# Self-attention, cross-attention and a routed low-rank expert layer with LayerNorms

A Trainium2 kernel in raw Bass, and a series of changes to it. Each change is traced through the code, then its result is given.

The kernel runs three phases, `self_attention`, `cross_attention` and `experts`, each as one program per engine, over 8 batches of 128 tokens and 512 features. Many products are formed from high and low `F32R` parts and summed in eight PSUM banks; `acc` keeps the residual rows of all batches in SBUF. In the first and last phase `steps` pipelines the batches: step `t` starts batch `t`, continues batch `t - 1` and finishes batch `t - 2`, with `par` choosing between paired buffers. Each engine issues its own instructions in order, and within a phase every dependency between engines, and between instructions of the Vector or Pool engine, rests on a semaphore increment attached to the producer, or to a later instruction of its engine, and a `wait_ge` in front of the consumer.

## The inputs

The reference program's inputs, by name, type and shape:

~~~text
x: float32 [8, 128, 512]
ctx_4096: float32 [8, 128, 512]
mask_BxSxS2_bk0: bool [8, 128, 128]
L0_attn_Wq: float32 [512, 512]
L0_attn_Wk: float32 [128, 512]
L0_attn_Wv: float32 [128, 512]
L0_attn_Wo: float32 [512, 512]
L0_xattn_position_bias: float32 [32, 128, 128]
L0_xattn_ln_weight: float32 [512]
L0_xattn_w_q: float32 [4096, 512]
L0_xattn_w_k: float32 [4096, 512]
L0_xattn_w_v: float32 [4096, 512]
L0_xattn_w_out: float32 [512, 4096]
L0_ffn_W_base: float32 [512, 512]
L0_ffn_b_base: float32 [512]
L0_ffn_lora_A: float32 [16, 8, 512]
L0_ffn_lora_B: float32 [16, 512, 8]
L0_ffn_router_W: float32 [16, 512]
L0_ffn_router_b: float32 [16]
L0_ffn_domain_prior: float32 [16]
L0_ffn_active: int32 [4]
~~~

## The kernel

This version passes the check below. Parts that the changes do not touch are left out, as marked.

~~~python
from contextlib import ExitStack
import numpy as np
import concourse.bass as bass
from concourse import mybir
ALU = mybir.AluOpType
ACT = mybir.ActivationFunctionType
AX_X = mybir.AxisListType.X
F32 = mybir.dt.float32
F32R = mybir.dt.float32r
I32 = mybir.dt.int32
U8 = mybir.dt.uint8
P = 128
B, T, D = 8, 128, 512
KC = D // P
H1, G1, DH1 = 32, 8, 16
R1 = H1 // G1
KV1 = G1 * DH1
STK = 4 * DH1
H2, DH2 = 32, 128
HG = 2
NG = H2 // HG
HALF = B // 2
TILES = 2 * HG
E, RK, EA = 16, 8, 4
LN_EPS = 1e-5
PRIOR_EPS = 1e-12
SCALING = 2.0
MASKED = -1.0e30
FLOOR = -1.0e29
PARTS = ((0, 0), (0, 1), (1, 0))
def gate(nc, spare):
    nc.vector.memset(spare, 0.0)
class Chain:
    def __init__(self, eng, sem, start):
        self.eng, self.sem, self.start, self.n = eng, sem, start, 0
    def link(self, ins):
        self.n += 1
        ins.then_inc(self.sem, 1)
        self.eng.wait_ge(self.sem, self.start + self.n)
def build(nc, a):
    out_d = a["out"].rearrange("b t d -> (b t) d")
    with ExitStack() as whole:
        def sb(ctx, name, shape, dt=F32):
            return ctx.enter_context(nc.sbuf_tensor(name, shape, dt))
        def sem(name):
            return whole.enter_context(nc.semaphore(name))
        banks = [whole.enter_context(nc.psum_tensor(f"bank{i}", [P, 512], F32)) for i in range(8)]
        xnT = [sb(whole, f"xnT_{s}", [P, KC, B * T], F32R) for s in ("hi", "lo")]
        acc = sb(whole, "acc", [P, B, D])
        stage = sb(whole, "stage", [P, KC * B * T])
        ident = sb(whole, "ident", [P, P])
        spare = sb(whole, "spare", [P, 4])
        s_stage = self_attention(nc, a, whole, sb, sem, banks, xnT, acc, stage, ident, spare)
        s_experts_in = cross_attention(nc, a, whole, sb, sem, banks, xnT, acc, stage, s_stage, ident, spare)
        experts(nc, a, whole, sb, sem, banks, acc, stage, s_experts_in, ident, spare, out_d)
def f32(ap):
    return ap.bitcast(F32)
def at_least(eng, sem, value):
    if not isinstance(value, int) or value > 0:
        eng.wait_ge(sem, value)
def live(b):
    return not isinstance(b, int) or 0 <= b < B
def steps(eng, step):
    step(0, 0)
    step(1, 1)
    with eng.Fori(1, B // 2) as pair:
        step(2 * pair, 0)
        step(2 * pair + 1, 1)
    step(B, 0)
    step(B + 1, 1)
def self_attention(nc, a, whole, sb, sem, banks, xnT, acc, stage, ident, spare):
    with ExitStack() as ctx:
        NW = D + 2 * KV1 + D
        w_raw = [sb(ctx, f"w1_raw{i}", [P, NW]) for i in range(2)]
        w = [sb(ctx, f"w1_{s}", [P, KC, NW], F32R) for s in ("hi", "lo")]
        xT_raw = sb(ctx, "xT_raw", [P, KC, T])
        xT = [sb(ctx, f"xT_{s}", [P, KC, T], F32R) for s in ("hi", "lo")]
        rope = sb(ctx, "rope", [P, 4, DH1])
        causal = sb(ctx, "causal", [P, T])
        lnw = sb(ctx, "lnw", [P, D])
        minus_half = sb(ctx, "minus_half", [P, 1])
        eps = sb(ctx, "eps", [P, 1])
        rot_a = sb(ctx, "rot_a", [P, D + KV1])
        rot_b = sb(ctx, "rot_b", [P, D + KV1])
        rot = sb(ctx, "rot", [P, D + KV1])
        q3 = sb(ctx, "q3", [P, H1, STK])
        k3 = sb(ctx, "k3", [P, G1, 2, STK])
        q3T = sb(ctx, "q3T", [P, 2, H1 // 2, T], F32R)
# ... lines 89 to 97 left out
        y = sb(ctx, "y1", [P, D])
        x1 = sb(ctx, "x1", [P, D])
        xn = sb(ctx, "xn", [P, D])
        st = sb(ctx, "st1", [P, 6])
# ... lines 102 to 107 left out
        HB = H1 // 2
# ... lines 109 to 128 left out
        def _(sp):
            for c in range(KC):
                if c >= 2:
                    sp.wait_ge(s_wlo, c - 1)
                sp.dma_start(w_raw[c % 2][:], a["w1"][c]).then_inc(s_w[c % 2], 16)
                if c == 0:
                    sp.dma_start(xT_raw[:], a["xT"][0]).then_inc(s_x, 16)
                if c == 1:
                    sp.dma_start(ident[:], a["ident"]).then_inc(s_const, 16)
                    sp.dma_start(rope[:], a["rope"]).then_inc(s_const, 16)
                    sp.dma_start(causal[:], a["causal"]).then_inc(s_const, 16)
                    sp.dma_start(lnw[:], a["lnw"].partition_broadcast(P)).then_inc(s_const, 16)
            with sp.Fori(1, B) as b:
                sp.wait_ge(s_xlo, b)
                sp.dma_start(xT_raw[:], a["xT"][bass.ds(b, 1)].rearrange("b p c t -> p (b c) t")).then_inc(s_x, 16)
        @block.gpsimd
        def _(pool):
            nc.gpsimd.memset(minus_half[:], -0.5)
            nc.gpsimd.memset(eps[:], LN_EPS)
            nc.gpsimd.memset(v1[:], 1.0)
            nc.gpsimd.memset(q3[:], 0.0)
            nc.gpsimd.memset(k3[:], 0.0)
            nc.gpsimd.memset(f32(k3T[:]), 0.0).then_inc(s_fill, 1)
            pool.wait_ge(s_fill, 1)
            nc.gpsimd.dma_start(acc[:], a["x"]).then_inc(s_res, 16)
            nc.gpsimd.dma_start(stage[:], a["cT"]).then_inc(s_stage, 16)
            def step(t, par):
                for j in range(G1):
                    if live(t - 1):
                        n = (t - 1) * G1 + j
                        pool.wait_ge(s_mx, n + 1)
                        nc.gpsimd.tensor_tensor(sm[:, j % 2], sm[:, j % 2],
                                                mx[:, j % 2].rearrange("p (r one) -> p r one", one=1)
                                                .broadcast_to([P, R1, T]), ALU.subtract).then_inc(s_sub, 1)
                    if j == 0 and live(t):
                        pool.wait_ge(s_xhi, t + 1)
                        nc.gpsimd.tensor_tensor(xT[1][:], xT_raw[:], f32(xT[0][:]), ALU.subtract).then_inc(s_xlo, 1)
                    if j == 3 and live(t):
                        pool.wait_ge(s_rk, t + 1)
                        at_least(pool, s_k3lo, t)
                        nc.gpsimd.tensor_tensor(rot[:], rot_a[:], rot_b[:], ALU.add).then_inc(s_rot, 1)
                    if j == 4 and live(t - 2):
                        link = Chain(pool, c_pool, 4 * (t - 2))
                        pool.wait_ge(s_mv, t - 1)
                        link.link(nc.gpsimd.tensor_tensor(cols[:, 0:1], mv[:, 1:2], eps[:], ALU.add))
                        link.link(nc.gpsimd.tensor_tensor(cols[:, 0:1], cols[:, 0:1], minus_half[:], ALU.pow))
                        link.link(nc.gpsimd.tensor_tensor(cols[:, 1:2], cols[:, 0:1], cols[:, 0:1], ALU.mult))
                        nc.gpsimd.tensor_tensor(cols[:, 1:2], cols[:, 1:2], mv[:, 1:2], ALU.mult).then_inc(c_pool, 1)
                        assert link.n == 3
                        pool.wait_ge(c_pool, 4 * (t - 2) + 4)
                        nc.gpsimd.tensor_tensor(cols[:, 2:3], cols[:, 1:2], eps[:], ALU.add)\
                            .then_inc(s_r, 1)
                        pool.wait_ge(s_r, 2 * (t - 2) + 1)
                        nc.gpsimd.tensor_tensor(cols[:, 3:4], cols[:, 2:3], minus_half[:], ALU.pow).then_inc(s_r, 1)
                    if j == 5 and live(t):
                        pool.wait_ge(s_hi3, t + 1)
                        nc.gpsimd.tensor_tensor(q3[:, :, 2 * DH1:3 * DH1],
                                                rot[:, 0:D].rearrange("p (h d) -> p h d", d=DH1),
                                                q3[:, :, 0:DH1], ALU.subtract).then_inc(s_q3lo, 1)
                    if j == 5 and live(t - 2):
                        pool.wait_ge(s_x1, t - 1)
                        nc.gpsimd.tensor_tensor(acc[:, bass.ds(t - 2, 1), :].rearrange("p b d -> p (b d)"), x1[:],
                                                x1[:], ALU.add).then_inc(s_acc, 1)
            steps(pool, step)
        @block.scalar
        def _(act):
            for c in range(KC):
                act.wait_ge(s_w[c % 2], 16 * (c // 2) + 16)
                nc.scalar.copy(w[0][:, c], w_raw[c % 2][:]).then_inc(s_whi, 1)
            act.wait_ge(s_fill, 1)
            def step(t, par):
                for j in range(G1):
                    b, i, n = tile(t, j, 1)
                    if live(b):
                        act.wait_ge(s_sub, n + 1)
                        at_least(act, s_pt, n - 1)
                        nc.scalar.activation(pr[:, i % 2], sm[:, i % 2], ACT.Exp).then_inc(s_p, 1)
                    b, i, n = tile(t, j, 2)
                    if live(b):
                        act.wait_ge(s_pt, n + 1)
                        at_least(act, s_pv, n - 1)
                        nc.scalar.copy(prT[:, i % 2], PT[:].rearrange("p (r t) -> p r t", r=R1)).then_inc(s_ptc, 1)
                    if j == 0 and live(t):
                        act.wait_ge(s_x, 16 * t + 16)
                        at_least(act, s_kv, t)
                        nc.scalar.copy(xT[0][:], xT_raw[:]).then_inc(s_xhi, 1)
                    if j == 2 and live(t - 2):
                        act.wait_ge(s_onT, t - 1)
                        nc.scalar.copy(onT[0][:], TA[:].rearrange("p (c t) -> p c t", c=KC)).then_inc(s_onhi, 1)
                    if j == 4 and live(t):
                        act.wait_ge(s_rot, t + 1)
                        nc.scalar.copy(q3[:, :, 0:2 * DH1].bitcast(F32R).rearrange("p h (two d) -> p h two d", two=2),
                                       rot[:, 0:D].rearrange("p (h one d) -> p h one d", one=1, d=DH1)
                                       .broadcast_to([P, H1, 2, DH1]))
                        nc.scalar.copy(k3[:, :, 0, 0:DH1].bitcast(F32R),
                                       rot[:, D:D + KV1].rearrange("p (g d) -> p g d", d=DH1)).then_inc(s_hi3, 1)
                    if j == 6 and live(t - 2):
                        act.wait_ge(s_xnT, t - 1)
                        nc.scalar.copy(xnT[0][:, :, bass.ds((t - 2) * T, T)],
                                       KVB[:].rearrange("p (c t) -> p c t", c=KC)).then_inc(s_xnhi, 1)
                    if j >= 6 and live(t):
                        for m in (range(2) if j == 6 else range(2, 6)):
                            act.wait_ge(s_t3, 6 * t + m + 1)
                            src = tb[m % 2][:].rearrange("p (h t) -> p h t", h=4)
                            if m < 4:
                                nc.scalar.copy(q3T[:, par, 4 * m:4 * m + 4, :], src).then_inc(s_q3T, 1)
                                continue
                            g = slice(4 * (m - 4), 4 * (m - 4) + 4)
                            nc.scalar.copy(k3T[0:STK, par, g, 0:T], src[0:STK])
                            nc.scalar.copy(k3T[STK:P, par, g, T:2 * T], src[STK:P]).then_inc(s_k3T, 1)
            steps(act, step)
        @block.vector
        def _(dve):
# ... lines 242 to 246 left out
            def turn(ps, lo, n, tab):
# ... lines 248 to 251 left out
                def table(i, x, y):
                    return rope[:, tab + i:tab + i + 1, x:y].broadcast_to([P, nh, y - x])
                nc.vector.tensor_tensor(ra, src, table(0, 0, DH1), ALU.mult)
                nc.vector.tensor_tensor(rb[:, :, 0:half], src[:, :, half:DH1], table(1, 0, half), ALU.mult)
                return nc.vector.tensor_tensor(rb[:, :, half:DH1], src[:, :, 0:half], table(1, half, DH1), ALU.mult)
            def normalise(b, i):
                o = o_bank[i][:, 0:HB * (DH1 + 1)].rearrange("p (h d) -> p h d", d=DH1 + 1)
                hs = slice(i * HB, (i + 1) * HB)
                dve.wait_ge(s_pv, G1 * b + (i + 1) * G1 // 2)
                nc.vector.reciprocal(rs[:, hs], o[:, :, DH1]).then_inc(s_rs, 1)
                dve.wait_ge(s_rs, 2 * b + i + 1)
                at_least(dve, s_onT, b)
                nc.vector.tensor_tensor(on[:, hs, :], o[:, :, 0:DH1],
                                        rs[:, hs].rearrange("p (h one) -> p h one", one=1)
                                        .broadcast_to([P, HB, DH1]), ALU.mult).then_inc(s_on, 1)
            def step(t, par):
                for j in range(G1):
                    if live(t - 1):
                        n = (t - 1) * G1 + j
                        dve.wait_ge(s_s, n + 1)
                        at_least(dve, s_p, n - 1)
                        gate(nc, spare[:, j % 2:j % 2 + 1])
                        for r in range(R1):
                            ins = nc.vector.tensor_tensor_reduce(
                                sm[:, j % 2, r], s_bank[j % 2][:, r * T:(r + 1) * T], causal[:], 1.0, MASKED,
                                ALU.add, ALU.max, mx[:, j % 2, r:r + 1])
                        ins.then_inc(s_mx, 1)
                    if j == 1 and live(t - 2):
# ... lines 280 to 287 left out
                    if j == 3 and live(t):
                        dve.wait_ge(s_kv, t + 1)
                        turn(KVB, D, KV1, 2).then_inc(s_rk, 1)
                        nc.vector.tensor_copy(v1[:, par, :, 0:DH1],
                                              KVB[:, KV1:2 * KV1].rearrange("p (g d) -> p g d", d=DH1))\
                            .then_inc(s_v1, 1)
                    if j == 4 and live(t - 2):
                        dve.wait_ge(s_wout, t - 1)
                        at_least(dve, s_res, 16)
                        nc.vector.tensor_tensor(y[:], QB[:], acc[:, bass.ds(t - 2, 1), :].rearrange("p b d -> p (b d)"),
                                                ALU.add).then_inc(s_y, 1)
                        dve.wait_ge(s_y, t - 1)
                        nc.vector.bn_stats(st[:], y[:]).then_inc(s_bn, 1)
                        dve.wait_ge(s_bn, t - 1)
                        gate(nc, spare[:, 2:3])
                        nc.vector.bn_aggr(mv[:], st[:]).then_inc(s_mv, 1)
                    if j == 5 and live(t):
                        dve.wait_ge(s_hi3, t + 1)
                        nc.vector.tensor_copy(k3[:, :, 0, 2 * DH1:3 * DH1], k3[:, :, 0, 0:DH1])
                        nc.vector.tensor_tensor(k3[:, :, 0, DH1:2 * DH1],
                                                rot[:, D:D + KV1].rearrange("p (g d) -> p g d", d=DH1),
# ... lines 309 to 311 left out
                    if j == 5 and live(t - 2):
                        dve.wait_ge(s_r, 2 * (t - 1))
                        nc.vector.tensor_scalar(x1[:], y[:], mv[:, 0:1], cols[:, 0:1], ALU.subtract, ALU.mult)\
                            .then_inc(s_x1, 1)
                        dve.wait_ge(s_x1, t - 1)
                        nc.vector.scalar_tensor_tensor(out=xn[:], in0=x1[:], scalar=cols[:, 3:4], in1=lnw[:],
                                                       op0=ALU.mult, op1=ALU.mult).then_inc(s_xn, 1)
                    if j == 6 and live(t - 1):
                        normalise(t - 1, 0)
                    if j == 7 and live(t - 2):
                        dve.wait_ge(s_xnhi, t - 1)
                        nc.vector.tensor_tensor(xnT[1][:, :, bass.ds((t - 2) * T, T)],
                                                KVB[:].rearrange("p (c t) -> p c t", c=KC),
                                                f32(xnT[0][:, :, bass.ds((t - 2) * T, T)]), ALU.subtract)\
                            .then_inc(s_xnlo, 1)
            steps(dve, step)
        @block.tensor
        def _(pe):
# ... lines 330 to 335 left out
            def x_times(bank, lo, n):
                return product(nc, bank[:, 0:n], [[(xT[p][:, c, :], w[q][:, c, lo:lo + n]) for c in range(KC)]
                                                  for p, q in PARTS])
            def stacks(t, m):
# ... lines 340 to 344 left out
                if m == 1 and live(t - 2):
                    pe.wait_ge(s_y, t - 1)
                if m >= 2:
                    pe.wait_ge(s_q3T, 4 * t + m - 1)
# ... lines 349 to 351 left out
            def step(t, par):
                for j in range(G1):
                    if live(t - 1):
                        n = (t - 1) * G1 + j
                        if j == 0:
                            pe.wait_ge(s_q3T, 4 * t)
                            pe.wait_ge(s_k3T, 2 * t)
                        at_least(pe, s_mx, n - 1)
                        for k in range(2):
                            ins = nc.tensor.matmul(s_bank[j % 2][:, 2 * k * T:2 * (k + 1) * T],
                                                   q3T[:, 1 - par, 2 * j + k, :], k3T[:, 1 - par, j, :],
                                                   start=True, stop=True)
                        ins.then_inc(s_s, 1)
                    b, i, n = tile(t, j, 2)
                    if live(b):
                        pe.wait_ge(s_p, n + 1)
                        four(PT, [pr[:, i % 2, r] for r in range(R1)]).then_inc(s_pt, 1)
                    if j == 1 and live(t):
                        pe.wait_ge(s_xlo, t + 1)
                        x_times(QB, 0, D).then_inc(s_q, 1)
                    if j == 2 and live(t):
                        at_least(pe, s_xnlo, t - 2)
                        x_times(KVB, D, 2 * KV1).then_inc(s_kv, 1)
                    if j == 2 and live(t - 2):
                        pe.wait_ge(s_on, 2 * (t - 1))
                        four(TA, [on[:, 8 * c:8 * c + 8, :].rearrange("p h d -> p (h d)") for c in range(KC)])\
                            .then_inc(s_onT, 1)
                    if j == 3 and live(t - 2):
                        pe.wait_ge(s_onlo, t - 1)
# ... lines 381 to 414 left out
def cross_attention(nc, a, whole, sb, sem, banks, xnT, acc, stage, s_stage, ident, spare):
    with ExitStack() as ctx:
# ... lines 417 to 438 left out
        S = banks[0:2]
        PQ, PK, PT, PO = banks[2:6]
        PX = banks[6:8]
# ... lines 442 to 458 left out
        DVE_CHAIN = 3
# ... lines 460 to 472 left out
        def _(sp):
            def load_qk(i, g):
                sp.dma_start(qk_raw[i][:], one(a["wqk"], g)[:, :, i].rearrange("g p q c j -> p (g q) c j"))\
                    .then_inc(s_qk_in[i], 16)
            def load_v(g):
                sp.dma_start(v_raw[:], one(a["wv"], g).rearrange("g p c j -> p (g c) j")).then_inc(s_v_in, 16)
            def load_o(g):
                sp.dma_start(o_raw[:], one(a["wo"], g).rearrange("g p i n -> p (g i) n")).then_inc(s_o_in, 16)
            def load_bias(g):
                sp.dma_start(bias[:], one(a["bias"], g).rearrange("g p i k -> p (g i) k")).then_inc(s_bias_in, 16)
            load_qk(0, 0)
            load_v(0)
            load_qk(1, 0)
            sp.dma_start(mask8[:], a["mask"]).then_inc(s_mask_in, 16)
            load_bias(0)
            load_o(0)
            sp.wait_ge(s_clo, KC)
            at = 0
            for name in EXPERT_INPUTS:
                n = a[name].shape[1]
                sp.dma_start(stage[:, at:at + n], a[name]).then_inc(s_experts_in, 16)
                at += n
            with sp.Fori(0, NG - 1) as g:
                sp.wait_ge(s_wv, g + 1)
                load_v(g + 1)
                sp.wait_ge(s_wqk[0], g + 1)
                load_qk(0, g + 1)
                sp.wait_ge(s_wqk[1], g + 1)
                load_qk(1, g + 1)
                sp.wait_ge(s_wo, g + 1)
                load_o(g + 1)
                sp.wait_ge(s_bm, TILES * g + TILES)
                load_bias(g + 1)
        @block.gpsimd
        def _(pool):
            def bias_mask(g, s, first):
                n = TILES * g + s
                if s == 0:
                    pool.wait_ge(s_bias_in, 16 * g + 16)
                if not first or s >= 2:
                    pool.wait_ge(s_nm, n - 1)
                nc.gpsimd.tensor_tensor(bm[:, s % 2], mask[:, HALF * (s // HG):HALF * (s // HG + 1), :],
                                        bias[:, s % HG:s % HG + 1, :].broadcast_to([P, HALF, T]), ALU.add)\
                    .then_inc(s_bm, 1)
            pool.wait_ge(s_mask, 1)
            for s in range(TILES):
                bias_mask(0, s, True)
            with pool.Fori(1, NG) as g:
                for s in range(TILES):
                    bias_mask(g, s, False)
# ... lines 523 to 567 left out
            def step(g, first, last):
                for s in range(TILES):
                    n = TILES * g + s
                    if s == 2:
                        if not last:
                            hi_v(g + 1)
                        hi_o(g, first)
                        if not last:
                            hi_qk(0, g + 1)
                    if s == 3 and not last:
                        hi_qk(1, g + 1)
                    exps(n, s, first)
                    if not (last and s == TILES - 1):
                        copy_qk(n + 1, s + 1)
                    prev = not (first and s == 0)
                    if prev:
                        copy_prT(n - 1, first and s == 1)
                    b = (HALF + 2 * s) % B
                    has_v = not (last and s >= 2)
                    used = (None if first else TILES * g) if s < 2 else TILES * g + 2
                    if has_v:
                        copy_v(2 * n + HALF, b, used)
                    if prev:
                        at_hi(n - 1, (s - 1) % TILES, old_out(g, s, first))
                    if has_v:
                        copy_v(2 * n + HALF + 1, b + 1, used)
                if last:
                    n = TILES * NG
                    copy_prT(n - 1, False)
                    at_hi(n - 1, TILES - 1, B * (NG - 1))
# ... lines 598 to 608 left out
        def _(dve):
            def lo(parts, raw, s_h, s_done, count):
                dve.wait_ge(s_h, count)
                nc.vector.tensor_tensor(parts[1][:], raw[:], f32(parts[0][:]), ALU.subtract).then_inc(s_done, 1)
            def masked_scores(n, s, first, link):
                dve.wait_ge(s_s, n + 1)
                dve.wait_ge(s_bm, n + 1)
                if not first or s >= 2:
                    dve.wait_ge(s_e, n - 1)
                gate(nc, spare[:, s % 2:s % 2 + 1])
                for k in range(HALF):
                    ins = nc.vector.tensor_tensor_reduce(sm[:, s % 2, k], S[s % 2][:, k * T:(k + 1) * T],
                                                         bm[:, s % 2, k], 1.0, FLOOR, ALU.add, ALU.max,
                                                         mx[:, s % 2, k:k + 1])
                link.link(ins)
                nc.vector.tensor_scalar(nmx[:, s % 2], mx[:, s % 2], -1.0, None, ALU.mult).then_inc(s_nm, 1)
            def normalise(n, s, link):
                dve.wait_ge(s_e, n + 1)
                link.link(nc.vector.tensor_scalar(rsum[:, s % 2], sums[:, s % 2], 0.5, None, ALU.max))
                link.link(nc.vector.reciprocal(rsum[:, s % 2], rsum[:, s % 2]))
                nc.vector.tensor_tensor(pr[:, s % 2], pr[:, s % 2],
                                        rsum[:, s % 2].rearrange("p (b one) -> p b one", one=1)
                                        .broadcast_to([P, HALF, T]), ALU.mult).then_inc(s_p, 1)
            def at_lo(n, s):
                dve.wait_ge(s_ah, n + 1)
                nc.vector.tensor_tensor(at[1][:, s // HG, s % HG], PO[:], f32(at[0][:, s // HG, s % HG]),
                                        ALU.subtract).then_inc(s_al, 1)
            def accumulate(n, j, b):
                dve.wait_ge(s_out, 2 * n - HALF + j + 1)
                dve.wait_ge(s_acc, 2 * n - HALF)
                nc.vector.tensor_tensor(acc[:, b], acc[:, b], PX[b % 2][:], ALU.add).then_inc(s_acc, 1)
            def step(g, first, last):
                for s in range(TILES):
                    n = TILES * g + s
                    link = Chain(dve, c_dve, DVE_CHAIN * n)
                    if s == 2 and not last:
                        lo(wv, v_raw, s_wv_h, s_wv, g + 2)
                    if s == 2:
                        lo(wo, o_raw, s_wo_h, s_wo, g + 1)
                    masked_scores(n, s, first, link)
                    if s == 2 and not last:
                        lo(wqk[0], qk_raw[0], s_wqk_h[0], s_wqk[0], g + 2)
                    if s == 3 and not last:
                        lo(wqk[1], qk_raw[1], s_wqk_h[1], s_wqk[1], g + 2)
                    normalise(n, s, link)
                    assert link.n == DVE_CHAIN
                    if not (first and s == 0):
                        at_lo(n - 1, (s - 1) % TILES)
                    if not (first and s < 2):
                        for j in range(2):
                            accumulate(n, j, (HALF + 2 * s + j) % B)
                if last:
                    n = TILES * NG
                    at_lo(n - 1, TILES - 1)
                    for j in range(HALF):
                        accumulate(n, j, HALF + j)
            dve.wait_ge(s_mask_in, 16)
            nc.vector.tensor_scalar(mask[:], mask8[:], -1.0, -MASKED, ALU.add, ALU.mult).then_inc(s_mask, 1)
            lo(wqk[0], qk_raw[0], s_wqk_h[0], s_wqk[0], 1)
            for c in range(KC):
# ... lines 669 to 675 left out
        def _(pe):
# ... lines 677 to 718 left out
            def step(g, first, last):
                for s in range(TILES):
                    n = TILES * g + s
                    prev, sp = not (first and s == 0), (s - 1) % TILES
                    has_v = not (last and s >= 2)
                    had_out = not (first and s < 3)
                    scores(n, s, first)
                    if not (last and s == TILES - 1):
                        project_qk(g if s < TILES - 1 else g + 1, (s + 1) % TILES)
                    if prev:
                        transposes(n - 1, sp)
                    for j in range(2):
                        if has_v:
                            b = (HALF + 2 * s + j) % B
                            pe.wait_ge(s_wv, g + 1 if s < 2 else g + 2)
                            if had_out:
                                pe.wait_ge(s_acc, 2 * n - 5 + j)
                            pe.wait_ge(s_vc, 2 * n + 3 + j)
                            project_v(b)
                        if j == 0 and prev:
                            v_ready = B * g if s == 0 else B * g + HALF * (sp // HG + 1)
                            pv(n - 1, sp, v_ready, first and s == 1)
                    if not (first and s < 2):
                        half = 0 if s >= 2 else 1
                        if s in (0, 2):
                            pe.wait_ge(s_al, n)
                        if s == 2:
                            pe.wait_ge(s_wo, g + 1)
                        for j in range(2):
                            if has_v:
                                pe.wait_ge(s_vc, 2 * n + HALF + 1 + j)
                            else:
                                pe.wait_ge(s_acc, 2 * n - 5 + j)
                            output((HALF + 2 * s + j) % B, half)
                if last:
                    n = TILES * NG
                    transposes(n - 1, TILES - 1)
                    pv(n - 1, TILES - 1, B * NG, False)
                    pe.wait_ge(s_al, n)
                    for j in range(HALF):
                        pe.wait_ge(s_acc, 2 * n - 5 + j)
                        output(HALF + j, 1)
            project_qk(0, 0, True)
# ... lines 762 to 766 left out
            groups(pe, step)
    return s_experts_in
EXPERT_INPUTS = ("wbase", "war", "wB", "b_base", "router_b", "prior", "iota")
def experts(nc, a, whole, sb, sem, banks, acc, stage, s_in, ident, spare, out_d):
# ... lines 771 to 775 left out
    NE = E * RK + E
    wb_raw = views["wbase"].rearrange("p (c n) -> p c n", c=KC)
    war = views["war"].rearrange("p (c n) -> p c n", c=KC)
    wB, b_base, router_b, prior, iota = (views[k] for k in EXPERT_INPUTS[2:])
    with ExitStack() as ctx:
        wb = [sb(ctx, f"wb_{s}", [P, KC, D], F32R) for s in ("hi", "lo")]
        minus_half = sb(ctx, "minus_half2", [P, 1])
        eps = sb(ctx, "eps2", [P, 1])
        active = sb(ctx, "active", [P, EA], I32)
        active_f = sb(ctx, "active_f", [P, EA])
        hit = sb(ctx, "hit", [P, E])
        prior_eps = sb(ctx, "prior_eps", [P, E])
        count = sb(ctx, "count", [P, E])
        logit0 = sb(ctx, "logit0", [P, E])
# ... lines 790 to 792 left out
        logit = sb(ctx, "logit", [P, E])
        nmax = sb(ctx, "nmax", [P, 1])
        alpha = sb(ctx, "alpha", [P, E])
        asum = sb(ctx, "asum", [P, 1])
        u = sb(ctx, "u", [P, E, RK])
        uT = sb(ctx, "uT", [P, T])
        y = sb(ctx, "y2", [P, D])
        o = sb(ctx, "o2", [P, 2, D])
        st = [sb(ctx, f"st2_{k}", [P, 6]) for k in "xy"]
        mv = [sb(ctx, f"mv2_{k}", [P, 2]) for k in "xy"]
        rstd = [sb(ctx, f"rstd_{k}", [P, 1]) for k in "xy"]
        XT, AR, UT = banks[0:3]
        BASE = banks[3:5]
        s_act_in = sem("c_active_in")
        s_whi, s_wlo, s_pe, s_lp = sem("c_w_hi"), sem("c_w_lo"), sem("c_prior_eps"), sem("c_log_prior")
        s_half = sem("c_minus_half")
        s_bn, s_mv, s_ve, s_r = ([sem(f"c_{n}_{k}") for k in "xy"] for n in ("bn", "mean_var", "var_eps", "rstd"))
        s_x2, s_xb, s_xt, s_xh, s_xl = (sem("c_" + n) for n in ("x2", "x2_bias", "x2_transposed", "x2T_hi", "x2T_lo"))
        s_ar, s_lg, s_nm, s_e, s_u, s_ut, s_uc, s_mm = (sem("c_" + n) for n in (
            "experts_a", "logits", "negmax", "alpha_exp", "u", "u_transposed", "uT", "sum"))
        s_y, s_o, s_st = sem("c_y"), sem("c_o"), [sem(f"c_stored{i}") for i in range(2)]
        c_dve, c_pre = sem("c_dve_chain"), sem("c_pre_chain")
        N_IN = 16 * len(EXPERT_INPUTS)
        SUMS = 4
        block = ctx.enter_context(nc.Block())
        @block.sync
        def _(sp):
            sp.dma_start(active[:], a["active"].partition_broadcast(P)).then_inc(s_act_in, 16)
            with sp.Fori(0, B // 2) as pair:
                for i in range(2):
                    sp.wait_ge(s_o, 2 * pair + i + 1)
                    sp.dma_start(out_d[bass.ds((2 * pair + i) * T, T), :], o[:, i]).then_inc(s_st[i], 16)
            for i in range(2):
                sp.wait_ge(s_st[i], 16 * B // 2)
        @block.gpsimd
        def _(pool):
            nc.gpsimd.memset(eps[:], LN_EPS)
            nc.gpsimd.memset(minus_half[:], -0.5).then_inc(s_half, 1)
            pool.wait_ge(s_half, 1)
            pool.wait_ge(s_in, N_IN)
            def step(t, par):
                for k, b in ((1, t - 2), (0, t)):
                    if live(b):
                        pool.wait_ge(s_mv[k], b + 1)
                        nc.gpsimd.tensor_tensor(rstd[k][:], mv[k][:, 1:2], eps[:], ALU.add)\
                            .then_inc(s_ve[k], 1)
                        pool.wait_ge(s_ve[k], b + 1)
                        nc.gpsimd.tensor_tensor(rstd[k][:], rstd[k][:], minus_half[:], ALU.pow).then_inc(s_r[k], 1)
                if live(t):
                    pool.wait_ge(s_x2, t + 1)
                    nc.gpsimd.tensor_tensor(acc[:, bass.ds(t, 1), :].rearrange("p b d -> p (b d)"), x2[:], b_base,
                                            ALU.add).then_inc(s_xb, 1)
            steps(pool, step)
        @block.scalar
        def _(act):
            act.wait_ge(s_in, N_IN)
            nc.scalar.copy(wb[0][:], wb_raw).then_inc(s_whi, 1)
            act.wait_ge(s_pe, 1)
            nc.scalar.activation(logit0[:], prior_eps[:], ACT.Ln).then_inc(s_lp, 1)
            def step(t, par):
                if live(t - 1):
                    act.wait_ge(s_nm, t)
                    nc.scalar.activation(alpha[:], logit[:], ACT.Exp, bias=nmax[:]).then_inc(s_e, 1)
                if live(t):
                    act.wait_ge(s_xt, t + 1)
                    nc.scalar.copy(x2T[0][:], XT[:].rearrange("p (c t) -> p c t", c=KC))
                    nc.scalar.copy(x2T_f[:], XT[:].rearrange("p (c t) -> p c t", c=KC)).then_inc(s_xh, 1)
                if live(t - 1):
                    act.wait_ge(s_ut, t)
                    nc.scalar.copy(uT[:], UT[:, 0:T]).then_inc(s_uc, 1)
            steps(act, step)
        @block.vector
        def _(dve):
            pre = Chain(dve, c_pre, 0)
            dve.wait_ge(s_act_in, 16)
            dve.wait_ge(s_in, N_IN)
            nc.vector.tensor_scalar(prior_eps[:], prior, PRIOR_EPS, None, ALU.add).then_inc(s_pe, 1)
            pre.link(nc.vector.tensor_copy(active_f[:], active[:]))
            pre.link(nc.vector.tensor_scalar(count[:], iota, active_f[:, 0:1], None, ALU.is_equal))
            for k in range(1, EA):
                pre.link(nc.vector.tensor_scalar(hit[:], iota, active_f[:, k:k + 1], None, ALU.is_equal))
                pre.link(nc.vector.tensor_tensor(count[:], count[:], hit[:], ALU.add))
            dve.wait_ge(s_lp, 1)
            pre.link(nc.vector.tensor_tensor(logit0[:], logit0[:], router_b, ALU.add))
            pre.link(nc.vector.tensor_scalar(hit[:], count[:], 0.0, MASKED, ALU.is_equal, ALU.mult))
            pre.link(nc.vector.tensor_tensor(logit0[:], logit0[:], hit[:], ALU.add))
            dve.wait_ge(s_whi, 1)
            nc.vector.tensor_tensor(wb[1][:], wb_raw, f32(wb[0][:]), ALU.subtract).then_inc(s_wlo, 1)
            def stats(k, src, b):
                nc.vector.bn_stats(st[k][:], src).then_inc(s_bn[k], 1)
                dve.wait_ge(s_bn[k], b + 1)
                gate(nc, spare[:, 2 + k:3 + k])
                nc.vector.bn_aggr(mv[k][:], st[k][:]).then_inc(s_mv[k], 1)
            def norm(k, dst, src, b):
                dve.wait_ge(s_r[k], b + 1)
                return nc.vector.tensor_scalar(dst, src, mv[k][:, 0:1], rstd[k][:], ALU.subtract, ALU.mult)
            def row(b):
                return acc[:, bass.ds(b, 1), :].rearrange("p b d -> p (b d)")
            def step(t, par):
                if live(t - 2):
                    dve.wait_ge(s_mm, t - 1)
                    at_least(dve, s_o, t - 2)
                    nc.vector.tensor_tensor(y[:], BASE[par][:], row(t - 2), ALU.add).then_inc(s_y, 1)
                if live(t):
                    stats(0, row(t), t)
                if live(t - 2):
                    dve.wait_ge(s_y, t - 1)
                    stats(1, y[:], t - 2)
                if live(t - 1):
                    dve.wait_ge(s_ar, t)
                    nc.vector.tensor_tensor(logit[:], AR[:, E * RK:NE], logit0[:], ALU.add).then_inc(s_lg, 1)
                    dve.wait_ge(s_lg, t)
                    nc.vector.tensor_reduce(nmax[:], logit[:], AX_X, ALU.max, negate=True).then_inc(s_nm, 1)
                if live(t):
                    at_least(dve, s_xb, t)
                    norm(0, x2[:], row(t), t).then_inc(s_x2, 1)
                if live(t - 1):
                    link = Chain(dve, c_dve, SUMS * (t - 1))
                    dve.wait_ge(s_e, t)
                    link.link(nc.vector.tensor_tensor(alpha[:], alpha[:], count[:], ALU.mult))
                    link.link(nc.vector.reduce_sum(asum[:], alpha[:], AX_X))
                    link.link(nc.vector.reciprocal(asum[:], asum[:]))
                    link.link(nc.vector.tensor_scalar(alpha[:], alpha[:], asum[:], SCALING, ALU.mult, ALU.mult))
                    assert link.n == SUMS
                    nc.vector.tensor_tensor(u[:], AR[:, 0:E * RK].rearrange("p (e r) -> p e r", r=RK),
                                            alpha[:].rearrange("p (e one) -> p e one", one=1)
                                            .broadcast_to([P, E, RK]), ALU.mult).then_inc(s_u, 1)
                if live(t):
                    dve.wait_ge(s_xh, t + 1)
                    nc.vector.tensor_tensor(x2T[1][:], XT[:].rearrange("p (c t) -> p c t", c=KC), f32(x2T[0][:]),
                                            ALU.subtract).then_inc(s_xl, 1)
                if live(t - 2):
                    at_least(dve, s_st[par], 8 * (t - 2 - par))
                    norm(1, o[:, par], y[:], t - 2).then_inc(s_o, 1)
            steps(dve, step)
        @block.tensor
        def _(pe):
            pe.wait_ge(s_in, N_IN)
            pe.wait_ge(s_wlo, 1)
            def step(t, par):
                if live(t - 1):
                    pe.wait_ge(s_xl, t)
                    at_least(pe, s_u, t - 1)
                    for c in range(KC):
                        ins = nc.tensor.matmul(AR[:, 0:NE], x2T_f[:, c, :], war[:, c, :],
                                               start=c == 0, stop=c == KC - 1)
                    ins.then_inc(s_ar, 1)
                    at_least(pe, s_y, t - 2)
                    pairs = [(x2T[p][:, c, :], wb[q][:, c, :]) for p, q in PARTS for c in range(KC)]
                    for i, (lhs, rhs) in enumerate(pairs):
                        nc.tensor.matmul(BASE[1 - par][:], lhs, rhs, start=i == 0, stop=False)
                if live(t):
                    pe.wait_ge(s_x2, t + 1)
                    for c in range(KC):
                        ins = nc.tensor.transpose(XT[:, c * T:(c + 1) * T], x2[:, c * P:(c + 1) * P], ident[:])
                    ins.then_inc(s_xt, 1)
                if live(t - 1):
                    pe.wait_ge(s_u, t)
                    nc.tensor.transpose(UT[:, 0:T], u[:].rearrange("p e r -> p (e r)"), ident[:]).then_inc(s_ut, 1)
                    pe.wait_ge(s_uc, t)
                    nc.tensor.matmul(BASE[1 - par][:], uT[:], wB, start=False, stop=True).then_inc(s_mm, 1)
            steps(pe, step)
def rope_tables():
# ... lines 956 to 970 left out
def kernel(x, ctx_4096, mask_BxSxS2_bk0, L0_attn_Wq, L0_attn_Wk, L0_attn_Wv, L0_attn_Wo, L0_xattn_position_bias,
# ... lines 972 to 976 left out
    def arr(v):
        return np.asarray(v)
# ... lines 979 to 1016 left out
    for name, v in arrays.items():
        ins[f"in_{name}"] = np.ascontiguousarray(v)
        aps[name] = nc.dram_tensor(f"in_{name}", v.shape, mybir.dt.from_np(v.dtype), kind="ExternalInput").ap()
    aps["out"] = nc.dram_tensor("out_0", (B, T, D), F32, kind="ExternalOutput").ap()
# ... lines 1021 to 1024 left out
~~~

## The check

Each version is built for the chip and then run in the instruction-level simulator with its race detector on. The run must end, and the outputs must be finite and agree with the reference within bounds. A version can fail by a data race (a PSUM bank conflict among them), a semaphore race, a deadlock, NaN or inf, wrong values, a read of memory that it has not written, or a refusal by the build. The simulator fills memory that was never written with NaN and refuses most reads of bytes that still belong to an earlier tile.

## Change 1, to the kernel above

~~~diff
--- before.py
+++ after.py
@@ -780,7 +780,6 @@
     with ExitStack() as ctx:
         wb = [sb(ctx, f"wb_{s}", [P, KC, D], F32R) for s in ("hi", "lo")]
         minus_half = sb(ctx, "minus_half2", [P, 1])
-        eps = sb(ctx, "eps2", [P, 1])
         active = sb(ctx, "active", [P, EA], I32)
         active_f = sb(ctx, "active_f", [P, EA])
         hit = sb(ctx, "hit", [P, E])
@@ -826,7 +825,6 @@
                 sp.wait_ge(s_st[i], 16 * B // 2)
         @block.gpsimd
         def _(pool):
-            nc.gpsimd.memset(eps[:], LN_EPS)
             nc.gpsimd.memset(minus_half[:], -0.5).then_inc(s_half, 1)
             pool.wait_ge(s_half, 1)
             pool.wait_ge(s_in, N_IN)
@@ -834,7 +832,7 @@
                 for k, b in ((1, t - 2), (0, t)):
                     if live(b):
                         pool.wait_ge(s_mv[k], b + 1)
-                        nc.gpsimd.tensor_tensor(rstd[k][:], mv[k][:, 1:2], eps[:], ALU.add)\
+                        nc.gpsimd.tensor_scalar(rstd[k][:], mv[k][:, 1:2], 1.0, LN_EPS, ALU.mult, ALU.add)\
                             .then_inc(s_ve[k], 1)
                         pool.wait_ge(s_ve[k], b + 1)
                         nc.gpsimd.tensor_tensor(rstd[k][:], rstd[k][:], minus_half[:], ALU.pow).then_inc(s_r[k], 1)
~~~

The change removes the `eps` buffer and its memset from `experts` and has Pool form `rstd[k]` with a `tensor_scalar` that multiplies by 1.0 and adds `LN_EPS`. Two things are to be checked: whether the new instruction leaves `mv[k][:, 1:2]` plus `LN_EPS` in `rstd[k]` before the `pow` reads it, and whether `s_half` still covers every memset that later Pool instructions in `experts` rely on.

`nc.vector.bn_aggr(mv[k][:], st[k][:]).then_inc(s_mv[k], 1)` writes the variance, and Pool passes `pool.wait_ge(s_mv[k], b + 1)`, one increment per batch, before it reads `mv[k][:, 1:2]`. The new operands `1.0, LN_EPS, ALU.mult, ALU.add` give variance times 1.0 plus 1e-5, the sum that the constant column gave. The instruction still carries `.then_inc(s_ve[k], 1)`, and `pool.wait_ge(s_ve[k], b + 1)` stands in front of the `pow`. All eight Pool cores have therefore written `rstd[k]` before the `pow` reads it, and `norm` waits for `s_r[k]` after that.

One memset remains at the head of the Pool program: `nc.gpsimd.memset(minus_half[:], -0.5).then_inc(s_half, 1)`. It takes `s_half` from 0 to 1, and `pool.wait_ge(s_half, 1)` follows directly. The Pool instructions in `step` read `mv`, `rstd`, `minus_half`, `x2`, `b_base` and immediates. Of these only `minus_half` comes from a memset, so the single increment covers it, and the removed buffer has lost its reader together with its writer.

Verdict: it passes the check.

Result: the version passed the check.

## Change 2, on top of change 1

~~~diff
--- before.py
+++ after.py
@@ -49,7 +49,7 @@
         acc = sb(whole, "acc", [P, B, D])
         stage = sb(whole, "stage", [P, KC * B * T])
         ident = sb(whole, "ident", [P, P])
-        spare = sb(whole, "spare", [P, 4])
+        spare = sb(whole, "spare", [P, 1])
         s_stage = self_attention(nc, a, whole, sb, sem, banks, xnT, acc, stage, ident, spare)
         s_experts_in = cross_attention(nc, a, whole, sb, sem, banks, xnT, acc, stage, s_stage, ident, spare)
         experts(nc, a, whole, sb, sem, banks, acc, stage, s_experts_in, ident, spare, out_d)
@@ -68,6 +68,9 @@
         step(2 * pair + 1, 1)
     step(B, 0)
     step(B + 1, 1)
+def inverse_root(nc, link, v, scale, r, minus_half):
+    link.link(nc.gpsimd.tensor_scalar(r, v, scale, LN_EPS, ALU.mult, ALU.add))
+    return nc.gpsimd.tensor_tensor(r, r, minus_half, ALU.pow)
 def self_attention(nc, a, whole, sb, sem, banks, xnT, acc, stage, ident, spare):
     with ExitStack() as ctx:
         NW = D + 2 * KV1 + D
@@ -79,7 +82,6 @@
         causal = sb(ctx, "causal", [P, T])
         lnw = sb(ctx, "lnw", [P, D])
         minus_half = sb(ctx, "minus_half", [P, 1])
-        eps = sb(ctx, "eps", [P, 1])
         rot_a = sb(ctx, "rot_a", [P, D + KV1])
         rot_b = sb(ctx, "rot_b", [P, D + KV1])
         rot = sb(ctx, "rot", [P, D + KV1])
@@ -144,7 +146,6 @@
         @block.gpsimd
         def _(pool):
             nc.gpsimd.memset(minus_half[:], -0.5)
-            nc.gpsimd.memset(eps[:], LN_EPS)
             nc.gpsimd.memset(v1[:], 1.0)
             nc.gpsimd.memset(q3[:], 0.0)
             nc.gpsimd.memset(k3[:], 0.0)
@@ -170,13 +171,12 @@
                     if j == 4 and live(t - 2):
                         link = Chain(pool, c_pool, 4 * (t - 2))
                         pool.wait_ge(s_mv, t - 1)
-                        link.link(nc.gpsimd.tensor_tensor(cols[:, 0:1], mv[:, 1:2], eps[:], ALU.add))
-                        link.link(nc.gpsimd.tensor_tensor(cols[:, 0:1], cols[:, 0:1], minus_half[:], ALU.pow))
+                        link.link(inverse_root(nc, link, mv[:, 1:2], 1.0, cols[:, 0:1], minus_half[:]))
                         link.link(nc.gpsimd.tensor_tensor(cols[:, 1:2], cols[:, 0:1], cols[:, 0:1], ALU.mult))
                         nc.gpsimd.tensor_tensor(cols[:, 1:2], cols[:, 1:2], mv[:, 1:2], ALU.mult).then_inc(c_pool, 1)
                         assert link.n == 3
                         pool.wait_ge(c_pool, 4 * (t - 2) + 4)
-                        nc.gpsimd.tensor_tensor(cols[:, 2:3], cols[:, 1:2], eps[:], ALU.add)\
+                        nc.gpsimd.tensor_scalar(cols[:, 2:3], cols[:, 1:2], 1.0, LN_EPS, ALU.mult, ALU.add)\
                             .then_inc(s_r, 1)
                         pool.wait_ge(s_r, 2 * (t - 2) + 1)
                         nc.gpsimd.tensor_tensor(cols[:, 3:4], cols[:, 2:3], minus_half[:], ALU.pow).then_inc(s_r, 1)
@@ -187,8 +187,8 @@
                                                 q3[:, :, 0:DH1], ALU.subtract).then_inc(s_q3lo, 1)
                     if j == 5 and live(t - 2):
                         pool.wait_ge(s_x1, t - 1)
-                        nc.gpsimd.tensor_tensor(acc[:, bass.ds(t - 2, 1), :].rearrange("p b d -> p (b d)"), x1[:],
-                                                x1[:], ALU.add).then_inc(s_acc, 1)
+                        nc.gpsimd.tensor_scalar(acc[:, bass.ds(t - 2, 1), :].rearrange("p b d -> p (b d)"), x1[:],
+                                                2.0, 1.0, ALU.mult, ALU.mult).then_inc(s_acc, 1)
             steps(pool, step)
         @block.scalar
         def _(act):
@@ -270,7 +270,7 @@
                         n = (t - 1) * G1 + j
                         dve.wait_ge(s_s, n + 1)
                         at_least(dve, s_p, n - 1)
-                        gate(nc, spare[:, j % 2:j % 2 + 1])
+                        gate(nc, spare[:])
                         for r in range(R1):
                             ins = nc.vector.tensor_tensor_reduce(
                                 sm[:, j % 2, r], s_bank[j % 2][:, r * T:(r + 1) * T], causal[:], 1.0, MASKED,
@@ -299,7 +299,7 @@
                         dve.wait_ge(s_y, t - 1)
                         nc.vector.bn_stats(st[:], y[:]).then_inc(s_bn, 1)
                         dve.wait_ge(s_bn, t - 1)
-                        gate(nc, spare[:, 2:3])
+                        gate(nc, spare[:])
                         nc.vector.bn_aggr(mv[:], st[:]).then_inc(s_mv, 1)
                     if j == 5 and live(t):
                         dve.wait_ge(s_hi3, t + 1)
@@ -615,7 +615,7 @@
                 dve.wait_ge(s_bm, n + 1)
                 if not first or s >= 2:
                     dve.wait_ge(s_e, n - 1)
-                gate(nc, spare[:, s % 2:s % 2 + 1])
+                gate(nc, spare[:])
                 for k in range(HALF):
                     ins = nc.vector.tensor_tensor_reduce(sm[:, s % 2, k], S[s % 2][:, k * T:(k + 1) * T],
                                                          bm[:, s % 2, k], 1.0, FLOOR, ALU.add, ALU.max,
@@ -879,7 +879,7 @@
             def stats(k, src, b):
                 nc.vector.bn_stats(st[k][:], src).then_inc(s_bn[k], 1)
                 dve.wait_ge(s_bn[k], b + 1)
-                gate(nc, spare[:, 2 + k:3 + k])
+                gate(nc, spare[:])
                 nc.vector.bn_aggr(mv[k][:], st[k][:]).then_inc(s_mv[k], 1)
             def norm(k, dst, src, b):
                 dve.wait_ge(s_r[k], b + 1)
@@ -889,7 +889,6 @@
             def step(t, par):
                 if live(t - 2):
                     dve.wait_ge(s_mm, t - 1)
-                    at_least(dve, s_o, t - 2)
                     nc.vector.tensor_tensor(y[:], BASE[par][:], row(t - 2), ALU.add).then_inc(s_y, 1)
                 if live(t):
                     stats(0, row(t), t)
~~~

The change narrows `spare` to one column, replaces `eps` operands with immediates, adds `inverse_root`, doubles `x1` by multiplication and drops the `s_o` wait before `y` is written. Two things are to be checked: whether successive `gate` memsets into the single column of `spare` are ordered, and whether `norm` has finished reading `y` for one batch before the next batch's sum overwrites it.

At step 1 of `self_attention` Vector handles tile n = 0 at `j` = 0 and tile n = 1 at `j` = 1. Each begins with `gate(nc, spare[:])`, a memset of the same single column. In front of the second memset stand `dve.wait_ge(s_s, n + 1)`, which asks for 2, and `at_least(dve, s_p, n - 1)`, which asks for 0 and emits nothing. The Tensor engine raises `s_s` to 2 after `at_least(pe, s_mx, n - 1)` with n = 1, again 0, so that increment does not depend on tile 0's reductions or memset. The second write of `spare` is unordered with the first: a data race. On a chip both memsets store 0.0 from one FIFO queue, so only the detector's rule is broken.

The second place is also faulty. `norm(1, o[:, par], y[:], t - 2)` reads `y` last in its step, while the next write waits only on `s_mm`, whose chain through `s_uc` and `s_ut` reaches back to `s_u`, raised before that read. `experts` runs after `self_attention`, so `spare` is met first.

Verdict: it fails with a data race.

Result: the version failed with a data race.

~~~text
RaceCondition: Single-core race (core 0)
WRITE(spare) without proper synchronization with prior op WRITE(spare) which is DVE instruction #15, but this WRITE is only synchronized with DVE instructions through #14.
Prior Instruction I-760 : DVE Memset wait:S[a_scores]>=1 out=[dt.float32@spare_set:[[1, 128], [1, 1]]] mode=Const constant=0 
Current Instruction I-766 : DVE Memset wait:S[a_scores]>=2 out=[dt.float32@spare_set:[[1, 128], [1, 1]]] mode=Const constant=0 
~~~

## Change 3, to the kernel above

~~~diff
--- before.py
+++ after.py
@@ -260,7 +260,6 @@
                 dve.wait_ge(s_pv, G1 * b + (i + 1) * G1 // 2)
                 nc.vector.reciprocal(rs[:, hs], o[:, :, DH1]).then_inc(s_rs, 1)
                 dve.wait_ge(s_rs, 2 * b + i + 1)
-                at_least(dve, s_onT, b)
                 nc.vector.tensor_tensor(on[:, hs, :], o[:, :, 0:DH1],
                                         rs[:, hs].rearrange("p (h one) -> p h one", one=1)
                                         .broadcast_to([P, HB, DH1]), ALU.mult).then_inc(s_on, 1)
@@ -937,7 +936,6 @@
                         ins = nc.tensor.matmul(AR[:, 0:NE], x2T_f[:, c, :], war[:, c, :],
                                                start=c == 0, stop=c == KC - 1)
                     ins.then_inc(s_ar, 1)
-                    at_least(pe, s_y, t - 2)
                     pairs = [(x2T[p][:, c, :], wb[q][:, c, :]) for p, q in PARTS for c in range(KC)]
                     for i, (lhs, rhs) in enumerate(pairs):
                         nc.tensor.matmul(BASE[1 - par][:], lhs, rhs, start=i == 0, stop=False)
~~~

The change removes the Vector engine's `s_onT` wait in `normalise` and the Tensor engine's `s_y` wait before the `BASE` matmuls in `experts`. Two things are to be checked: whether the remaining waits keep `normalise` from writing `on` until the previous batch's transposes into `TA` have read it, and whether they keep `BASE[1 - par]` from being overwritten until its earlier sum has been read into `y`.

The Tensor engine transposes batch `t - 2` from `on` into `TA` in the `j == 2` branch of step `t`. At `j` = 6 of that step it issues score tile n = 8(t - 1) + 6 and raises `s_s`. The Trainium skill, "TensorE: Matmul & The Clock Gate", states that matmuls start and complete in program order, and a transpose is a matmul. Vector passes `dve.wait_ge(s_s, n + 1)` at `j` = 6 before `normalise(t - 1, 0)`, so the old `on` has been read. For the second half, `dve.wait_ge(s_rs, 2 * b + i + 1)` needs 2b + 2 increments, one per call, so that call stands behind the first in Vector's queue and keeps its order.

Batch `t - 1` starts its sum in `BASE[1 - par]`, last used by batch `t - 3`. Vector read that sum into `y` in step `t - 1` and awaited its `s_y` count, t - 2, there. Only afterwards did it issue the `x2T[1]` subtraction that raises `s_xl` to t. `pe.wait_ge(s_xl, t)` remains, so the bank is free.

Verdict: it passes the check.

Result: the version passed the check.

## Change 4, on top of change 3

~~~diff
--- before.py
+++ after.py
@@ -369,7 +369,6 @@
                         pe.wait_ge(s_xlo, t + 1)
                         x_times(QB, 0, D).then_inc(s_q, 1)
                     if j == 2 and live(t):
-                        at_least(pe, s_xnlo, t - 2)
                         x_times(KVB, D, 2 * KV1).then_inc(s_kv, 1)
                     if j == 2 and live(t - 2):
                         pe.wait_ge(s_on, 2 * (t - 1))
@@ -795,8 +794,7 @@
         asum = sb(ctx, "asum", [P, 1])
         u = sb(ctx, "u", [P, E, RK])
         uT = sb(ctx, "uT", [P, T])
-        y = sb(ctx, "y2", [P, D])
-        o = sb(ctx, "o2", [P, 2, D])
+        y = sb(ctx, "y2", [P, 2, D])
         st = [sb(ctx, f"st2_{k}", [P, 6]) for k in "xy"]
         mv = [sb(ctx, f"mv2_{k}", [P, 2]) for k in "xy"]
         rstd = [sb(ctx, f"rstd_{k}", [P, 1]) for k in "xy"]
@@ -809,7 +807,7 @@
         s_x2, s_xb, s_xt, s_xh, s_xl = (sem("c_" + n) for n in ("x2", "x2_bias", "x2_transposed", "x2T_hi", "x2T_lo"))
         s_ar, s_lg, s_nm, s_e, s_u, s_ut, s_uc, s_mm = (sem("c_" + n) for n in (
             "experts_a", "logits", "negmax", "alpha_exp", "u", "u_transposed", "uT", "sum"))
-        s_y, s_o, s_st = sem("c_y"), sem("c_o"), [sem(f"c_stored{i}") for i in range(2)]
+        s_y, s_o, s_st = sem("c_y"), sem("c_o"), sem("c_stored")
         c_dve, c_pre = sem("c_dve_chain"), sem("c_pre_chain")
         N_IN = 16 * len(EXPERT_INPUTS)
         SUMS = 4
@@ -817,12 +815,11 @@
         @block.sync
         def _(sp):
             sp.dma_start(active[:], a["active"].partition_broadcast(P)).then_inc(s_act_in, 16)
-            with sp.Fori(0, B // 2) as pair:
-                for i in range(2):
-                    sp.wait_ge(s_o, 2 * pair + i + 1)
-                    sp.dma_start(out_d[bass.ds((2 * pair + i) * T, T), :], o[:, i]).then_inc(s_st[i], 16)
-            for i in range(2):
-                sp.wait_ge(s_st[i], 16 * B // 2)
+            with sp.Fori(0, B) as b:
+                sp.wait_ge(s_o, b + 1)
+                sp.dma_start(out_d[bass.ds(b * T, T), :], acc[:, bass.ds(b, 1), :].rearrange("p b d -> p (b d)"))\
+                    .then_inc(s_st, 16)
+            sp.wait_ge(s_st, 16 * B)
         @block.gpsimd
         def _(pool):
             nc.gpsimd.memset(eps[:], LN_EPS)
@@ -890,13 +887,12 @@
             def step(t, par):
                 if live(t - 2):
                     dve.wait_ge(s_mm, t - 1)
-                    at_least(dve, s_o, t - 2)
-                    nc.vector.tensor_tensor(y[:], BASE[par][:], row(t - 2), ALU.add).then_inc(s_y, 1)
+                    nc.vector.tensor_tensor(y[:, par], BASE[par][:], row(t - 2), ALU.add).then_inc(s_y, 1)
                 if live(t):
                     stats(0, row(t), t)
                 if live(t - 2):
                     dve.wait_ge(s_y, t - 1)
-                    stats(1, y[:], t - 2)
+                    stats(1, y[:, par], t - 2)
                 if live(t - 1):
                     dve.wait_ge(s_ar, t)
                     nc.vector.tensor_tensor(logit[:], AR[:, E * RK:NE], logit0[:], ALU.add).then_inc(s_lg, 1)
@@ -921,8 +917,7 @@
                     nc.vector.tensor_tensor(x2T[1][:], XT[:].rearrange("p (c t) -> p c t", c=KC), f32(x2T[0][:]),
                                             ALU.subtract).then_inc(s_xl, 1)
                 if live(t - 2):
-                    at_least(dve, s_st[par], 8 * (t - 2 - par))
-                    norm(1, o[:, par], y[:], t - 2).then_inc(s_o, 1)
+                    norm(1, row(t - 2), y[:, par], t - 2).then_inc(s_o, 1)
             steps(dve, step)
         @block.tensor
         def _(pe):
~~~

The change drops the `s_xnlo` wait before the `KVB` projection, gives `y` two halves, and writes the final result into `acc`, stored from there under one `s_st`. Two things are to be checked: whether all reads of `KVB` for the earlier batch finish before `x_times` overwrites it, and whether all earlier accesses to a row of `acc` finish before `norm` overwrites it for the store.

In step `t`, `x_times` overwrites the `KVB` from which batch `t - 3` was read in step `t - 1`: by Scalar into `xnT[0]`, then by Vector's `j == 7` subtraction, which awaits `s_xnhi`. At `j` = 2 the Tensor engine first passes `at_least(pe, s_mx, n - 1)` with n = 8(t - 1) + 2, so `s_mx` is at least 8(t - 1) + 1. That increment is step `t`'s `j` = 0 reduction, behind the subtraction and the `j == 3` reads in Vector's strict FIFO queue. All reads of `KVB` precede the write.

Pool writes row b = `t - 2` of `acc` in step b. `norm` awaits `s_r[1]` at b + 1, raised by Pool's `pow` of step b + 2, behind that write in each core's FIFO. Vector's last read of the row, the sum into `y[:, par]`, is closed by `dve.wait_ge(s_y, t - 1)`. That half of `y` was read two steps earlier, ahead of the `s_u` that leads to `s_mm`. SP stores after `s_o` reaches b + 1, and eight stores bring `s_st` to the awaited 128.

Verdict: it passes the check.

Result: the version passed the check.
